# A change to a kernel

A Trainium2 kernel in raw Bass. Each change is traced through the code before it is run; then its result is given, and at the end why.

## The inputs

From the reference program:

~~~python
kernel_name = 'mk_vit_tower_d2_tok_img1024_r4_e45bf7'
~~~

The reference program's inputs, by name, type and shape:

~~~text
x: float32 [32, 3, 96, 96]
L0_tok_W_lin: float32 [256, 768]
L0_tok_b_lin: float32 [256]
L0_tok_class_token: float32 [1, 1, 256]
L0_tok_position_embeddings: float32 [1, 37, 256]
L0_attn_wq: float32 [16, 64, 256]
L0_attn_wk: float32 [16, 64, 256]
L0_attn_wv: float32 [16, 64, 256]
L0_attn_wo: float32 [256, 1024]
L0_ffn_w1: float32 [256, 1024]
L0_ffn_b1: float32 [1024]
L0_ffn_w2: float32 [1024, 256]
L0_ffn_b2: float32 [256]
L1_attn_Wq: float32 [256, 1024]
L1_attn_Wk: float32 [256, 1024]
L1_attn_Wv: float32 [256, 1024]
L1_attn_Wo: float32 [1024, 256]
L1_attn_bo: float32 [256]
L1_ffn_gate_weight: float32 [8, 256]
L1_ffn_w1: float32 [8, 1024, 256]
L1_ffn_b1: float32 [8, 1024]
L1_ffn_w2: float32 [8, 256, 1024]
L1_ffn_b2: float32 [8, 256]
~~~

## The kernel

This version passes the check below. Parts that the changes do not touch are left out, as marked.

~~~python
from contextlib import ExitStack
import concourse.bass as bass
from concourse import mybir
F32 = mybir.dt.float32
F32R = mybir.dt.float32r
BF16 = mybir.dt.bfloat16
I32 = mybir.dt.int32
ALU = mybir.AluOpType
ACT = mybir.ActivationFunctionType
AX_X = mybir.AxisListType.X
P = 128
B, C, IMG, PATCH = 32, 3, 96, 16
SIDE = IMG // PATCH
TOK = SIDE * SIDE + 1
D = 256
KD = D // P
KF = C * PATCH * PATCH // P
HEADS, DH = 16, 64
HD = HEADS * DH
KO = HD // P
FF = 1024
KH = FF // P
E = 8
TOPK = 4 * 256 * 6
NLOG = B * TOK * E
GI = 3
GW = GI * TOK + 1
MASK_ROWS = TOK + GI
NG = -(-B // GI)
NTOK = [min(GI, B - g * GI) * TOK for g in range(NG)]
T = (NG - 1) * GW + NTOK[-1]
GC = 3
CW = GC * GW
# ... lines 34 to 43 stand in the diff
LAST = [max(u for u in range(NUNIT) if UNITS[u][0] == c) for c in range(NC)]
LN_ORDER = [(0, 0)] + [(i + n, j) for i in (0, 2) for c in range(NC) for n, j in ((0, c + 1), (1, c - 1))
                       if 0 <= j < NC] + [(1, NC - 1), (2, 0), (3, NC - 1)]
LN_ORDER.sort(key=lambda nc: (nc[0] // 2, 2 * (nc[1] - 1) + 4 * (nc[0] % 2) + nc[0] % 2))
LN_WHOLE = ((0, 0), (1, NC - 1), (2, 0), (3, NC - 1))
EPS = 1e-5
UNIT = 256.0
MAGIC = 1.5 * 2.0 ** 23
KNOT = 64.0
MAGIC_F = MAGIC / KNOT
MAGIC_Y = MAGIC / UNIT
MAGIC_F_BITS = 0x48400000
KNOT_BITS = int(KNOT) - 1
BL = 32
BIG = 3.4028234663852886e38
S_POS = 0
S_CLS = S_POS + KD * TOK
S_BLIN = S_CLS + KD
S_BO = S_BLIN + KD
S_B1F = S_BO + KD
S_B2F = S_B1F + KH
S_B1M = S_B2F + KD
S_B2M = S_B1M + E * KH
S_GATE = S_B2M + KD * E
S_END = S_GATE + KD * E
# ... lines 69 to 72 left out
def vit_tower(nc, x, w_lin, weights, small, ident_in, mask_in, b1_in, out):
    with ExitStack() as ctx:
# ... lines 75 to 78 left out
        h = sb("h", [P, KD, T])
        xn = sb("xn", [P, 2, KD, T], F32R)
# ... lines 81 to 84 left out
        ffs = sb("ffs", [P, 6, CW])
        w2f = sb("w2f", [P, PIECE])
        vbuf = sb("vbuf", [P, 2, HD])
        probs = sb("probs", [P, 4, QH * GW])
        probsT = sb("probsT", [P, 2, QH * GW])
# ... lines 90 to 93 left out
        prm = sb("prm", [P, S_END])
        addT = sb("addT", [P, KD, TOK])
        gateT = sb("gateT", [P, NG * GW], F32R)
        b1r = gateT[:, 0:FF]
        gateR = gateT[:, 0:2 * KD * GROWS].rearrange("p (a k e) -> p a k e", a=2, k=KD)
        one_r = sb("one_r", [P, 1], F32R)
        pick = sb("pick", [P, E], F32R)
        ident = sb("ident", [P, P])
        maska = sb("maska", [P, 2, GW])
        mean_w = sb("mean_w", [P, P])
        c_eps = sb("c_eps", [P, 1])
        c_magic = sb("c_magic", [P, 1])
        c_knot0 = sb("c_knot0", [P, 1])
        c_knot1 = sb("c_knot1", [P, 1])
        negmax = sb("negmax", [P, 4 * QH])
        sums = sb("sums", [P, 4 * QH])
        rsum = sb("rsum", [P, 4 * QH])
        count = sb("count", [P, 2])
        sign = sb("sign", [P, 1])
        rank = sb("rank", [P, 1])
        kth = sb("kth", [P, 1])
        found = sb("found", [P, 1], I32)
# ... lines 116 to 122 stand in the diff
        BD = [bank["D0"], bank["D1"]]
        BS = [bank["S0"], bank["S1"]]
        BT = [bank["T0"], bank["T1"]]
        BO = [bank["O0"], bank["O1"]]
        BH = BD + BS
        BF = BS + BD
        BJ = BD + [BO[1]]
        BLN = BT[1]
        small_in = sem("small_in")
        mats_in = sem("mats_in")
        raw_in = [sem("raw_in0"), sem("raw_in1")]
        patch_in = [sem(f"patch_in{n}") for n in range(NC - 1)]
        high_ready = sem("high_ready")
        x0_in = sem("x0_in")
        v0_in = sem("v0_in")
        w_in = sem("w_in")
        w_high = sem("w_high")
# ... lines 140 to 151 left out
        h_set = sem("h_set")
# ... lines 153 to 199 left out
        gt_high = sem("gt_high")
# ... lines 201 to 228 left out
        def piece_place(i):
            if i == 0:
                return [wslot[:, WSLOTS - 1, k, 0:KF * D] for k in range(2)]
            if i < FIRST_W:
                c = i - 1
                return [hid[:, c % 2, k, 0:KF * CHUNKS[c][1]] for k in range(2)]
# ... lines 235 to 252 left out
        def w_half(t, k):
            n = KF * D // 2
            return t[:, k * n:(k + 1) * n]
        def x0_half(t, k):
            n = KF * CHUNKS[0][1] // 2
            return t[:, k * n:(k + 1) * n]
        def piece_size(i):
            return KF * D if i == 0 else KF * CHUNKS[i - 1][1] if i < FIRST_W else PIECE
        def place_free(i):
            if i < FIRST_W:
                return (emb_mm, KD * (i - 2)) if i >= 3 else None
            j = i - FIRST_W
            if j < WSLOTS - 1:
                return None
            return [(emb_mm, KD * NC),
                    (qk_mm[0], 16 * NC - 4), None, (qk_mm[0], 16 * NC), (v_mm[0], NUNIT), (out_mm[0], KD * NC),
                    (ff1_mm, KH * NC), (qk_mm[1], 16 * NC - 4), (qk_mm[1], 16 * NC), (v_mm[1], NUNIT),
                    (out_mm[1], KD * NC),
                    ][j - 3] if j < 14 else ((m1_mm, m2_mm)[j % 2], (KH, KD)[j % 2] * NC * ((j - 14) // 2 + 1))
        W_QKVO = [0, 6]
        W_FF, W_MOE = 4, 10
        def weight(j, k, width):
            return wslot[:, slot(j), k, :].rearrange("p (a n) -> p a n", n=width)
        def wait_weight(eng, j):
            eng.wait_ge(*piece_split(FIRST_W + j))
        def v_half(u):
# ... lines 279 to 284 stand in the diff
                return t[:, 2 * k * CW:2 * (k + 1) * CW].rearrange("p (i n) -> p i n", i=2)
            if p % 3 == 0:
                three = [ffs[:, 2 * k:2 * k + 2, :] for k in range(3)]
            elif p % 3 == 1:
                three = ([pair(probs[:, :, :].rearrange("p s n -> p (s n)"), k) for k in range(2)]
                         + [pair(probsT[:, :, :].rearrange("p s n -> p (s n)"), 0)])
            else:
                flat = vbuf[:, :, :].rearrange("p s n -> p (s n)")
                three = [pair(flat, k) for k in range(3)]
            return [t[:, :, 0:w] for t in three]
        def ff_rows(p):
            c, m = 2 * p // KH, 2 * p % KH
            return work[:, KH * (c % 2) + m:KH * (c % 2) + m + 2, 0:CHUNKS[c][1]]
        def moe_add(pool, e, c, dc):
            a, w = MCHUNKS[c]
            j = (e * NC + c) * KD + dc
            pool.wait_ge(m_y, j + 1)
            if j >= KD * NC:
                pool.wait_ge(h_moe, j - KD * NC + 1)
            nc.gpsimd.tensor_tensor(h[:, dc, a:a + w], h[:, dc, a:a + w], moe_y(j)[:, 0:w],
                                    ALU.add).then_inc(h_moe, 1)
        def moe_first(pool, j):
            c, dc = j // KD, j % KD
            a, w = MCHUNKS[c]
# ... lines 309 to 313 left out
            nc.gpsimd.tensor_tensor(h[:, dc, a:a + w], h[:, dc, a:a + w], y, ALU.add).then_inc(h_moe, 1)
        SPREAD = [(e, c) for e in [1, 0] + list(range(2, E)) for c in range(NC)]
# ... lines 316 to 322 left out
        def moe_hid(s, k):
            j, m, w = s // KH, s % KH, MCHUNKS[s // KH % NC][1]
# ... lines 325 to 334 left out
        def out_pair(nt):
            return BO[0][:, 0:QH * GW].rearrange("p (m n) -> p m n", n=GW)[:, :, 0:nt]
        def halves(n, c):
            return sum((n, k) not in LN_WHOLE for k in range(c + 1))
# ... lines 339 to 343 left out
        def place_in_half(u):
            c, half, g = UNITS[u]
            return GROUPS[c].index(g), len(GROUPS[c])
# ... lines 347 to 374 left out
        def job_bank(kind, i):
            return BJ[JOB[kind, i] % 3]
        def out_bank(l, i):
            return BT[0] if (l, i) == (0, KD * NC - 1) else job_bank("out", i)
        def job_bank_free(l, kind, i):
            j = JOB[kind, i] - 3
# ... lines 381 to 391 left out
        def _(sp):
            for i in range(NPIECE):
# ... lines 394 to 404 left out
                elif i < FIRST_W:
                    a, w = CHUNKS[i - 1]
# ... lines 407 to 410 left out
                if i == 0:
                    n, w0 = KF // 2, CHUNKS[0][1]
# ... lines 413 to 422 left out
                if i == 1:
                    sp.dma_start(prm[:, :], small).then_inc(small_in, 16)
                if i == 2:
                    sp.dma_start(ident[:, :], ident_in).then_inc(mats_in, 16)
# ... lines 427 to 429 left out
            for c, (a, w) in enumerate(MCHUNKS):
                sp.wait_ge(h_moe, KD * NC * (E - 1) + KD * (c + 1))
# ... lines 432 to 434 left out
        def _(pool):
            nc.gpsimd.memset(mean_w[:, :], 1.0 / D).then_inc(consts, 1)
# ... lines 437 to 442 left out
            def split(i):
# ... lines 444 to 446 left out
                high, low = piece_place(i)
                nc.gpsimd.tensor_tensor(low, piece_raw(i), high.bitcast(F32), ALU.subtract).then_inc(pool_split, 1)
            def normalise(l):
                for q in range(2 * NUNIT):
                    nt, k = NTOK[UNITS[q // 2][2]], QH * (q % 4)
# ... lines 452 to 459 left out
            for e in range(1, E):
# ... lines 461 to 466 left out
        def split_products(pe, psum, w, xs, n, last_sem, between=None, first=True):
            k = 0
            for i in range(n):
                (wh, wl), (xh, xl) = w(i), xs(i)
                for a, b in ((wh, xh), (wh, xl), (wl, xh)):
                    mm = pe.matmul(psum, a, b, start=(first and k == 0), stop=(k == 3 * n - 1))
# ... lines 473 to 475 left out
            mm.then_inc(last_sem, 1)
        @block.tensor
        def _(pe):
            def hidden(slot, kk, a, w):
                return [hid[:, slot, k, kk * CW + a:kk * CW + a + w] for k in range(2)]
            def normed(kk, sl):
                return [xn[:, k, kk, sl] for k in range(2)]
            def embed_part(c, dc, ks, first, last):
                a, w = CHUNKS[c]
                wl = [wslot[:, WSLOTS - 1, k, 0:KF * D].rearrange("p (a n) -> p a n", n=D) for k in range(2)]
                for i in ks:
                    (wh, ww) = [t[:, i, dc * P:(dc + 1) * P] for t in wl]
                    (xh, xl) = [hid[:, c % 2, k, i * w:(i + 1) * w] for k in range(2)]
                    for a, b in ((wh, xh), (wh, xl), (ww, xh)):
                        mm = pe.matmul(BD[dc][:, 0:w], a, b, start=first, stop=(last and i == KF - 1 and a is ww))
                        first = False
                if last:
                    mm.then_inc(emb_mm, 1)
            def embed(c, dc):
                if dc == 0:
                    pe.wait_ge(*piece_split(1 + c))
                pe.wait_ge(h_set, KD * (c - 1) + dc + 1)
# ... lines 498 to 504 stand in the diff
                    n0, c0 = before(n, c)
                    pe.wait_ge(ln_out[n0], c0 + 1)
                if not whole:
                    pe.matmul(BLN[:, 0:w], mean_w[:, :], sq[:, 0, 0:w], start=True,
                              stop=True).then_inc(ln_mean[n], 1)
                    return
                for k in range(KD):
                    mm = pe.matmul(BLN[:, 0:w], mean_w[:, :], h[:, k, a:a + w],
# ... lines 513 to 519 stand in the diff
                    pe.matmul(BLN[:, 0:w], mean_w[:, :], sq[:, 0, 0:w], start=True,
                              stop=True).then_inc(ln_var[n], 1)
                    return
                for k in range(KD):
                    mm = pe.matmul(BLN[:, 0:w], mean_w[:, :], sq[:, k, 0:w],
                                   start=(k == 0), stop=(k == KD - 1))
# ... lines 526 to 532 stand in the diff
                split_products(pe, ROUTER_BANK[c][0:GROWS, 0:w],
                               lambda i: [gateR[:, k, i, :] for k in range(2)],
# ... lines 535 to 542 stand in the diff
                a, w = CHUNKS[c]
                if m == 0:
                    pe.wait_ge(ln_out[1], c + 1)
                if s == 0:
                    wait_weight(pe, W_FF)
                    pe.wait_ge(b1_ready, 3)
                    pe.wait_ge(s_exp[0], 2 * QH * NUNIT)
                elif s == 2:
                    pe.wait_ge(*job_bank_free(0, "out", KD * NC - 1))
                elif s == 3:
                    pe.wait_ge(v_dve[0], NUNIT)
                elif s >= 4:
                    pe.wait_ge(ff_t, s - 3)
                pe.matmul(BF[s % 4][:, 0:w], b1r[:, m * P:(m + 1) * P], one_r[:, 0:1].to_broadcast([P, w]), start=True, stop=False)
                split_products(pe, BF[s % 4][:, 0:w],
                               lambda i: [weight(W_FF, k, FF)[:, i, m * P:(m + 1) * P] for k in range(2)],
                               lambda i: normed(i, slice(a, a + w)), KD, ff1_mm, first=False)
            def ff_down(c, dc):
                a, w = CHUNKS[c]
# ... lines 562 to 567 left out
                w2 = w2f[:, :].rearrange("p (a n) -> p a n", n=D)
                for i in range(KH):
                    mm = pe.matmul(BO[dc][:, 0:w], w2[:, i, dc * P:(dc + 1) * P],
                                   work[:, KH * (c % 2) + i, 0:w], start=(i == 0), stop=(i == KH - 1))
                mm.then_inc(ff2_mm, 1)
            def attention(l, n):
                q_w, k_w, v_w, o_w = (W_QKVO[l] + i for i in range(4))
                def take_bank(kind, i):
                    if job_bank_free(l, kind, i):
                        pe.wait_ge(*job_bank_free(l, kind, i))
                def keep_busy(kind, i, n):
                    take_bank(kind, i)
                    for _ in range(n):
                        pe.matmul(job_bank(kind, i)[:, 0:P], mean_w[:, :], mean_w[:, :], start=True, stop=True)
                def project_qk(i):
                    c, row = i // 16, qk_row(i)
                    a, w = CHUNKS[c]
# ... lines 585 to 591 left out
                    split_products(pe, job_bank("qk", i)[:, 0:w],
                                   lambda k: [weight(wj, p, HD)[:, k, mc * P:(mc + 1) * P] for p in range(2)],
                                   lambda k: normed(k, slice(a, a + w)), KD, qk_mm[l])
                def project_v(u):
# ... lines 596 to 599 left out
                    split_products(pe, job_bank("v", u)[0:NTOK[g], :],
                                   lambda i: normed(i, cols(g)),
                                   lambda i: [weight(v_w, k, HD)[:, i, half * 512:(half + 1) * 512]
                                              for k in range(2)], KD, v_mm[l])
                def scores(u):
                    c, half, g = UNITS[u]
                    nt, a = NTOK[g], g * GW - CHUNKS[c][0]
# ... lines 607 to 612 left out
                    for i in range(QH):
                        for r in range(2):
                            m = QH * half + i
                            rows = slice(r * DH, (r + 1) * DH)
                            mm = pe.matmul(BS[r][0:nt, i * GW:i * GW + nt],
                                           work[rows, m, a:a + nt], work[rows, KO + m, a:a + nt],
                                           start=True, stop=True, skip_group_check=True)
                    mm.then_inc(s_mm[l], 1)
                def transposes(q):
                    nt = NTOK[UNITS[q // 2][2]]
# ... lines 623 to 625 left out
                    for i in range(QH):
                        mm = pe.transpose(BT[0][0:nt, i * GW:i * GW + nt],
                                          probs[0:nt, q % 4, i * GW:i * GW + nt], ident[0:nt, 0:nt])
                    mm.then_inc(t_mm[l], 1)
                def values(u):
                    c, half, g = UNITS[u]
                    nt = NTOK[g]
# ... lines 633 to 636 left out
                    for i in range(QH):
                        for r in range(2):
                            k = 2 * i + r
                            mm = pe.matmul(BO[0][r * DH:(r + 1) * DH, i * GW:i * GW + nt],
                                           v_half(u)[0:nt, k * DH:(k + 1) * DH],
                                           probsT[0:nt, r, i * GW:i * GW + nt], start=True, stop=True,
                                           skip_group_check=True)
                    mm.then_inc(o_mm[l], 1)
                def project_out(c, dc):
                    a, w = CHUNKS[c]
# ... lines 647 to 653 left out
                    split_products(pe, out_bank(l, KD * c + dc)[:, 0:w],
                                   lambda i: [weight(o_w, k, D)[:, i, dc * P:(dc + 1) * P] for k in range(2)],
# ... lines 656 to 745 left out
            def sum_counts(i):
                pe.wait_ge(cnt_ready, i + 1)
                pe.matmul(BT[1][:, 0:1], mean_w[:, :], count[:, i % 2:i % 2 + 1], start=True,
                          stop=True).then_inc(cnt_mm, 1)
            def moe_up(e, c):
                a, w = MCHUNKS[c]
# ... lines 752 to 755 left out
                for m in range(KH):
# ... lines 757 to 763 left out
                    split_products(pe, BH[s % 4][:, 0:w],
                                   lambda i: [weight(W_MOE + 2 * e, k, FF)[:, i, m * P:(m + 1) * P] for k in range(2)],
                                   lambda i: normed(i, slice(a, a + w)), KD, m1_mm)
# ... lines 767 to 783 left out
            def spread_gate(i):
                e, c = SPREAD[i]
                a, w = MCHUNKS[c]
# ... lines 787 to 791 left out
                pe.matmul(BT[i % 2][:, 0:w], pick[:, e:e + 1].to_broadcast([P, P]), gateT[:, a:a + w],
                          start=True, stop=True).then_inc(gb_mm, 1)
            def moe_down(e, c):
                a, w = MCHUNKS[c]
# ... lines 796 to 799 left out
                for dc in range(KD):
                    if j >= 1:
                        pe.wait_ge(m_y, KD * (j - 1) + dc + 1)
                    split_products(pe, BO[dc][:, 0:w],
                                   lambda i: [weight(W_MOE + 2 * e + 1, k, D)[:, i, dc * P:(dc + 1) * P]
# ... lines 805 to 809 left out
            steps = [(e, c) for e in range(E) for c in range(NC)]
# ... lines 811 to 816 left out
        def _(act):
            def high_part(i):
                landed(act, i)
                if place_free(i):
                    act.wait_ge(*place_free(i))
                nc.scalar.activation(piece_place(i)[0], piece_raw(i), ACT.Copy).then_inc(high_ready, 1)
            act.wait_ge(w_in, 16)
            nc.scalar.activation(w_half(piece_place(0)[0], 0), w_half(piece_raw(0), 0), ACT.Copy).then_inc(w_high, 1)
            act.wait_ge(x0_in, 16)
            nc.scalar.activation(x0_half(piece_place(1)[0], 0), x0_half(piece_raw(1), 0), ACT.Copy).then_inc(x0_high, 1)
            landed(act, 0)
            nc.scalar.activation(w_half(piece_place(0)[0], 1), w_half(piece_raw(0), 1), ACT.Copy).then_inc(high_ready, 1)
            landed(act, 1)
            nc.scalar.activation(x0_half(piece_place(1)[0], 1), x0_half(piece_raw(1), 1), ACT.Copy).then_inc(high_ready, 1)
            high_part(2)
            nc.scalar.preload_act_table_set("natural_log_exp_and_others")
            high_part(3)
# ... lines 834 to 847 stand in the diff
                    act.wait_ge(ln_out[n0], c0 + 1)
                nc.scalar.activation(rt[:, 0:w], BLN[:, 0:w], ACT.Ln,
                                     bias=c_eps[:, 0:1]).then_inc(ln_ln[n], 1)
                act.wait_ge(ln_ln[n], c + 1)
                nc.scalar.activation(rs[:, 0:w], rt[:, 0:w], ACT.Exp, scale=-0.5).then_inc(ln_rs[n], 1)
            def attention(l):
                def move_q(i):
                    w, row = CHUNKS[i // 16][1], qk_row(i)
                    act.wait_ge(qk_mm[l], i + 1)
                    nc.scalar.activation(work[:, row, 0:w], job_bank("qk", i)[:, 0:w], ACT.Copy,
                                         scale=DH ** -0.5 if row < KO else 1.0).then_inc(qk_act[l], 1)
                def exps(q):
                    nt = NTOK[UNITS[q // 2][2]]
                    for i in range(QH):
                        k = QH * (q % 4) + i
                        act.wait_ge(s_max[l], QH * q + i + 1)
                        nc.scalar.activation(probs[0:nt, q % 4, i * GW:i * GW + nt],
                                             probs[0:nt, q % 4, i * GW:i * GW + nt], ACT.Exp,
                                             bias=negmax[0:nt, k:k + 1], scale=-1.0,
                                             accum_out=sums[0:nt, k:k + 1]).then_inc(s_exp[l], 1)
                def high_out(u):
                    c, half, g = UNITS[u]
                    nt, a = NTOK[g], g * GW - CHUNKS[c][0]
# ... lines 871 to 906 left out
            def ff_load(s):
# ... lines 908 to 911 left out
                nc.scalar.activation(v, BF[s % 4][:, 0:CHUNKS[s // KH][1]], ACT.Identity,
                                     bias=c_magic[:, 0:1], scale=UNIT).then_inc(ff_t, 1)
            def ff_knots(p):
# ... lines 915 to 918 left out
                nc.scalar.activation(y0, y1, ACT.Gelu, bias=c_knot0[:, 0:1], scale=1.0 / UNIT).then_inc(ff_y0, 1)
                act.wait_ge(ff_y0, p + 1)
                nc.scalar.activation(y1, y1, ACT.Gelu, bias=c_knot1[:, 0:1], scale=1.0 / UNIT).then_inc(ff_y1, 1)
# ... lines 922 to 942 left out
            def spread(i):
                e, c = SPREAD[i]
                w = MCHUNKS[c][1]
# ... lines 946 to 948 left out
                nc.scalar.activation(moe_gate(e, c)[:, 0:w], BT[i % 2][:, 0:w], ACT.Copy).then_inc(gb_act, 1)
            for s in range(E * NC * KH):
                e, c, m = s // (NC * KH), s // KH % NC, s % KH
                w = MCHUNKS[c][1]
                if s in (2 * KH, 3 * KH):
                    high_part(FIRST_W + W_MOE + s // KH)
                if e >= 1 and e + 1 < E and c in (1, 2) and m == 0:
# ... lines 956 to 959 left out
                bias = prm[:, S_B1M + e * KH + m:S_B1M + e * KH + m + 1]
                nc.scalar.activation(moe_g(s)[:, 0:w], BH[s % 4][:, 0:w], ACT.Gelu_apprx_tanh,
                                     bias=bias).then_inc(m_gelu, 1)
                if s // KH >= 2:
                    act.wait_ge(m2_mm, KD * (s // KH - 1))
                nc.scalar.activation(moe_hid(s, 0), BH[s % 4][:, 0:w], ACT.Gelu_apprx_tanh,
                                     bias=bias).then_inc(m_high, 1)
# ... lines 967 to 969 left out
        def _(dve):
            done = [0]
            def tick(ins):
                done[0] += 1
                ins.then_inc(dve_line, 1)
                return done[0]
            def link(ins):
                dve.wait_ge(dve_line, tick(ins))
            def low_part(i):
                dve.wait_ge(high_ready, i + 1)
                high, low = piece_place(i)
                nc.vector.tensor_tensor(low, piece_raw(i), high.bitcast(F32), ALU.subtract).then_inc(start_split, 1)
            def low_quarter(i, k):
                dve.wait_ge(high_ready, i + 1 - past(i))
                high, low = piece_place(i)
                sl = slice(k * PIECE // SPLITS, (k + 1) * PIECE // SPLITS)
                nc.vector.tensor_tensor(low[:, sl], piece_raw(i)[:, sl], high.bitcast(F32)[:, sl],
                                        ALU.subtract).then_inc(dve_split if k == SPLITS - 1 else dve_part, 1)
            def set_h(c, dc):
                dve.wait_ge(emb_mm, KD * c + dc + 1)
                for g in GROUPS[c]:
                    ni = NTOK[g] // TOK
                    a = g * GW - CHUNKS[c][0]
                    ins = nc.vector.tensor_tensor(
                        h[:, dc, cols(g)].rearrange("p (i n) -> p i n", n=TOK),
                        BD[dc][:, a:a + NTOK[g]].rearrange("p (i n) -> p i n", n=TOK),
# ... lines 996 to 1002 stand in the diff
                    dve.wait_ge(ln_out[n0], c0 + 1)
                mean = BLN[:, 0:w].rearrange("p (a n) -> p a n", a=1).to_broadcast([P, KD, w])
# ... lines 1005 to 1030 stand in the diff
                link(nc.vector.tensor_tensor(x2, x2, rb, ALU.mult))
                link(nc.vector.tensor_copy(xn[:, 0, :, a:a + w], x2))
                nc.vector.tensor_tensor(xn[:, 1, :, a:a + w], x2, xn[:, 0, :, a:a + w].bitcast(F32),
                                        ALU.subtract).then_inc(ln_out[n], 1)
            def finish(n, c):
                apply(n, c, newton(n, c))
            def low_x0(k):
                dve.wait_ge(*((high_ready, 2) if k else (x0_high, 1)))
                high, low = piece_place(1)
                nc.vector.tensor_tensor(x0_half(low, k), x0_half(piece_raw(1), k), x0_half(high.bitcast(F32), k),
                                        ALU.subtract).then_inc(start_split if k else x0_low, 1)
            def low_w(k):
                dve.wait_ge(*((high_ready, 1) if k else (w_high, 1)))
                high, low = piece_place(0)
                nc.vector.tensor_tensor(w_half(low, k), w_half(piece_raw(0), k), w_half(high.bitcast(F32), k),
                                        ALU.subtract).then_inc(start_split if k else w_low, 1)
            low_w(0)
# ... lines 1048 to 1051 left out
            pos = prm[:, S_POS:S_CLS].rearrange("p (k n) -> p k n", k=KD)
            for k in range(KD):
                nc.vector.tensor_scalar(addT[:, k, 1:TOK], pos[:, k, 1:TOK], prm[:, S_BLIN + k:S_BLIN + k + 1],
                                        None, ALU.add).then_inc(params, 1)
            nc.vector.tensor_tensor(addT[:, :, 0], pos[:, :, 0], prm[:, S_CLS:S_BLIN], ALU.add).then_inc(params, 1)
            nc.vector.memset(pick[:, :].bitcast(F32), 0.0).then_inc(gt_pick, 1)
            nc.vector.memset(h[:, :, 0:(NG - 1) * GW].rearrange("p k (g n) -> p k g n", n=GW)[:, :, :, GW - 1:GW],
# ... lines 1059 to 1072 left out
            low_part(FIRST_W)
            set_h(3, 0)
            set_h(3, 1)
            low_part(FIRST_W + 1)
            def clear_gaps():
                dve.wait_ge(emb_mm, KD * NC)
                nc.vector.memset(
                    hid[:, :, :, :].rearrange("p s k (m n) -> p (s k m) n", n=GW)[:, :, GW - 1:GW].bitcast(F32), 0.0)
            def prepare():
                dve.wait_ge(gt_pick, 1)
                for row in (0, DH):
                    ins = nc.vector.tensor_copy(pick[row:row + E, :], ident[row:row + E, row:row + E])
                ins.then_inc(gt_pick, 1)
                dve.wait_ge(consts, 7)
                for row in (0, BL):
                    nc.vector.tensor_copy(b1r[row:row + 1, :], b1row[row:row + 1, :]).then_inc(b1_ready, 1)
                dve.wait_ge(b1_ready, 2)
# ... lines 1090 to 1096 stand in the diff
                dve.wait_ge(ff1_mm, KH * NC)
                nc.vector.memset(gateT[:, :].bitcast(F32), 0.0).then_inc(params, 1)
                dve.wait_ge(params, 4)
                gate_w = prm[:, S_GATE:S_END].rearrange("p (k e) -> p k e", k=KD)
                for row in (0, DH):
                    ins = nc.vector.tensor_copy(gateR[:, 0, :, row:row + E], gate_w)
                ins.then_inc(params, 1)
                dve.wait_ge(params, 5)
                for row in (0, DH):
                    ins = nc.vector.tensor_tensor(gateR[:, 1, :, row:row + E], gate_w,
                                                  gateR[:, 0, :, row:row + E].bitcast(F32), ALU.subtract)
                ins.then_inc(params, 1)
            def attention(l):
                def move_v(u):
                    c, half, g = UNITS[u]
                    dve.wait_ge(v_mm[l], u + 1)
                    if u >= 4:
                        dve.wait_ge(o_mm[l], u - 3)
                    nc.vector.tensor_copy(v_half(u)[0:NTOK[g], :], job_bank("v", u)[0:NTOK[g], :]).then_inc(v_dve[l], 1)
                def row_max(q):
                    nt = NTOK[UNITS[q // 2][2]]
# ... lines 1118 to 1122 left out
                    for i in range(QH):
                        k = QH * (q % 4) + i
                        nc.vector.tensor_tensor_reduce(
                            probs[0:nt, q % 4, i * GW:i * GW + nt], BS[q % 2][0:nt, i * GW:i * GW + nt],
                            maska[0:nt, l, 0:nt], -1.0, BIG, ALU.add, ALU.min,
                            negmax[0:nt, k:k + 1]).then_inc(s_max[l], 1)
                def invert_sums(q):
                    nt, k = NTOK[UNITS[q // 2][2]], QH * (q % 4)
                    dve.wait_ge(s_exp[l], QH * (q + 1))
                    nc.vector.reciprocal(rsum[0:nt, k:k + QH], sums[0:nt, k:k + QH]).then_inc(s_inv[l], 1)
                def move_t(q):
                    nt = NTOK[UNITS[q // 2][2]]
                    dve.wait_ge(t_mm[l], q + 1)
                    if q >= 2:
                        dve.wait_ge(o_mm[l], q // 2)
                    nc.vector.tensor_copy(
                        probsT[0:nt, q % 2, :].rearrange("p (h n) -> p h n", h=QH)[:, :, 0:nt],
                        BT[0][0:nt, 0:QH * GW].rearrange("p (h n) -> p h n", h=QH)[:, :, 0:nt],
                    ).then_inc(t_dve[l], 1)
                def low_out(u):
                    c, half, g = UNITS[u]
                    nt, a = NTOK[g], g * GW - CHUNKS[c][0]
                    dve.wait_ge(o_high[l], u + 1)
                    nc.vector.tensor_tensor(heads_out(1, c, half, a, nt), out_pair(nt),
                                            heads_out(0, c, half, a, nt).bitcast(F32),
                                            ALU.subtract).then_inc(o_low[l], 1)
                def add_out(c, dc):
                    a, w = CHUNKS[c]
                    dve.wait_ge(out_mm[l], KD * c + dc + 1)
                    ps = out_bank(l, KD * c + dc)
# ... lines 1153 to 1161 stand in the diff
                else:
                    for k in range(SPLITS):
                        low_quarter(FIRST_W + 8, k)
                add_halves(*ln_due(l, 0))
                for u in range(NUNIT + 2):
                    due = out_due(u)
                    if u < NUNIT:
                        row_max(2 * u)
                    if 0 <= u - 1 < NUNIT:
                        move_t(2 * u - 2)
                    if u < NUNIT:
                        row_max(2 * u + 1)
                    if l == 0 and NUNIT - 2 <= u < NUNIT:
                        low_quarter(FIRST_W + W_FF, 3 * (u - (NUNIT - 2)))
                    if u < NUNIT:
                        invert_sums(2 * u)
                    if 0 <= u - 1 < NUNIT:
# ... lines 1179 to 1242 left out
            def ff_sum(p):
                v, dy, y0 = ff_bufs(p)
                dve.wait_ge(ff_lin, p + 1)
                nc.vector.tensor_tensor(y0, y0, v, ALU.add).then_inc(ff_q, 1)
            def ff_round(p):
# ... lines 1248 to 1252 left out
                nc.vector.tensor_scalar(ff_rows(p), y0, MAGIC_Y, MAGIC_Y, ALU.add, ALU.subtract).then_inc(ff_hid, 2)
            def ff_out1(c, dc):
                a, w = CHUNKS[c]
                dve.wait_ge(ff2_mm, KD * c + dc + 1)
                t = probs[:, :, :].rearrange("p s n -> p (s n)")[:, 4 * CW:4 * CW + w]
                nc.vector.tensor_scalar(t, BO[dc][:, 0:w], prm[:, S_B2F + dc:S_B2F + dc + 1], MAGIC_Y, ALU.add,
                                        ALU.add).then_inc(ff2_ev, 1)
                dve.wait_ge(ff2_ev, KD * c + dc + 1)
                nc.vector.scalar_tensor_tensor(h[:, dc, a:a + w], t, MAGIC_Y, h[:, dc, a:a + w], ALU.subtract,
                                               ALU.add).then_inc(h_ff, 1)
# ... lines 1263 to 1307 left out
            full = (NG - 1) * E
            def start_search():
                dve.wait_ge(log_mm, NC)
                link(nc.vector.tensor_copy(logits[0:NTOK[0], 0:full], BT[0][0:NTOK[0], 0:full]))
                link(nc.vector.tensor_copy(logits[0:NTOK[-1], full:], BT[0][0:NTOK[-1], full:NG * E]))
                link(nc.vector.memset(found[:, :], 0))
            def search(i):
# ... lines 1315 to 1318 left out
                if i > 0:
                    bit = 31 - i
                    link(nc.vector.tensor_scalar(tryb[:, :], found[:, :], 1 << bit, None, ALU.bitwise_or))
                src, than = (logits, 0.0) if i == 0 else (keys, tryb[:, 0:1].bitcast(F32))
                nc.vector.tensor_scalar(below, src[:, :], than, None, ALU.is_lt, ALU.add,
                                        accum_out=count[:, i % 2:i % 2 + 1]).then_inc(cnt_ready, 1)
            def judge(i):
                bit = 31 - i
                dve.wait_ge(cnt_mm, i + 1)
                total = BT[1][:, 0:1]
                if i == 0:
                    link(nc.vector.tensor_scalar(sign[:, :], total, TOPK / D, -2.0, ALU.is_ge, ALU.mult))
                    link(nc.vector.tensor_scalar(sign[:, :], sign[:, :], 1.0, None, ALU.add))
                    link(nc.vector.tensor_scalar(rank[:, :], sign[:, :], (2 * TOPK - NLOG - 1) / (2 * D),
                                                 (NLOG + 1) / (2 * D), ALU.mult, ALU.add))
                    for rows, a, b in ((NTOK[0], 0, full), (NTOK[-1], full, NG * E)):
                        link(nc.vector.tensor_scalar(keys[0:rows, a:b], logits[0:rows, a:b], sign[0:rows, 0:1],
                                                     None, ALU.mult))
                else:
                    link(nc.vector.tensor_scalar(newb[:, :], total, rank[:, 0:1], float(1 << bit), ALU.is_lt,
                                                 ALU.mult))
                    link(nc.vector.tensor_tensor(found[:, :], found[:, :], newb[:, :], ALU.bitwise_or))
            def gate():
                link(nc.vector.tensor_scalar(kth[:, :], found[:, :].bitcast(F32), sign[:, 0:1], None, ALU.mult))
                nc.vector.scalar_tensor_tensor(logT, logT, kth[0:GROWS, 0:1], logT, ALU.is_ge,
# ... lines 1344 to 1353 stand in the diff
                dve.wait_ge(m_gelu, s + 1)
                dve.wait_ge(m_high, s + 1)
                nc.vector.tensor_tensor(moe_hid(s, 1), moe_g(s)[:, 0:w], moe_hid(s, 0).bitcast(F32),
                                        ALU.subtract).then_inc(m_hid, 1)
            def moe_out(e, c):
                for dc in range(KD):
                    moe_out1(e, c, dc)
            def moe_out1(e, c, dc):
                w = MCHUNKS[c][1]
                j = (e * NC + c) * KD + dc
                dve.wait_ge(m2_mm, j + 1)
                if e == 0:
                    nc.vector.tensor_scalar(moe_y0(j)[:, 0:w], BO[dc][:, 0:w],
                                            prm[:, S_B2M + dc * E:S_B2M + dc * E + 1], None,
                                            ALU.add).then_inc(m_y, 1)
                    return
                dve.wait_ge(gb_act, PLACE[e, c] + 1)
                if j >= KD * NC + 4:
                    dve.wait_ge(h_moe, j - 3)
                nc.vector.scalar_tensor_tensor(
                    moe_y(j)[:, 0:w], BO[dc][:, 0:w], prm[:, S_B2M + dc * E + e:S_B2M + dc * E + e + 1],
                    moe_gate(e, c)[:, 0:w], ALU.add, ALU.mult).then_inc(m_y, 1)
# ... lines 1376 to 1378 left out
            steps = [(e, c) for e in range(E) for c in range(NC)]
            for s in range(E * NC * KH):
                n, m = s // KH, s % KH
                if n >= NC and n + NC < E * NC:
# ... lines 1383 to 1414 left out
def layout(i):
    import numpy as np
    def rows(a):
        k = a.shape[0] // P
        return a.reshape(k, P, -1).transpose(1, 0, 2).reshape(P, -1)
    i = {k: np.asarray(v) for k, v in i.items()}
    col = np.array([g * GW + t for g in range(NG) for t in range(NTOK[g])])
    patch = np.array([c for n, c in enumerate(col) if n % TOK])
    px = i["x"].reshape(B, C, SIDE, PATCH, SIDE, PATCH).transpose(1, 3, 5, 0, 2, 4).reshape(C * PATCH * PATCH, -1)
    xt = np.zeros((C * PATCH * PATCH, T), np.float32)
    xt[:, patch] = px
    a = {"x": xt.reshape(KF, P, T).transpose(1, 0, 2), "w_lin": rows(i["L0_tok_W_lin"].T)}
    a["attn0"] = np.stack([rows(i[f"L0_attn_w{n}"].reshape(HD, D).T) for n in "qkv"]
                          + [rows(i["L0_attn_wo"].T)])
    a["ffn"] = np.stack([rows(i["L0_ffn_w1"]), rows(i["L0_ffn_w2"])])
    a["attn1"] = np.stack([rows(i[f"L1_attn_W{n}"]) for n in "qkvo"])
    w1, w2 = i["L1_ffn_w1"], i["L1_ffn_w2"]
    a["moe"] = np.stack([rows(w.T) for e in range(E) for w in (w1[e], w2[e])])
    a["small"] = np.concatenate(
        [rows(i["L0_tok_position_embeddings"][0].T)]
        + [rows(v.reshape(-1, 1)) for v in (i["L0_tok_class_token"], i["L0_tok_b_lin"], i["L1_attn_bo"],
                                            i["L0_ffn_b1"], i["L0_ffn_b2"])]
        + [rows(i["L1_ffn_b1"][e].reshape(-1, 1)) for e in range(E)]
        + [rows(i["L1_ffn_b2"].T), rows(i["L1_ffn_gate_weight"].T)], axis=1)
    t = np.arange(GW)
    r = np.arange(P)[:, None]
    other = t[None, :] // TOK != r // TOK
    late = t[None, :] > r
# ... lines 1443 to 1461 stand in the diff
~~~

## The check

Each version is built for the chip and then run in the instruction-level simulator with its race detector on. The run must end, and the outputs must be finite and agree with the reference within bounds. A version can fail by a data race, a semaphore race, a deadlock, NaN or inf, wrong values, a read of memory that it has not written, or a refusal by the build. The simulator fills memory that was never written with NaN and refuses most reads of bytes that still belong to an earlier tile. The race detector takes semaphore waits and drains, with what follows from them, as order. Queue order serves between TensorE's matmuls and transposes, except in the row-tile case below; on another engine it does not order a compute instruction's write after an earlier compute instruction's read, whatever the distance. It also counts as data races, when nothing orders them, two engines on one PSUM bank and 32-partition quadrant, reads included; two matmuls from different row tiles of one tiling mode into one bank and quadrant; and two Pool instructions in which different Q7 cores both read or both write the same 16 partitions, the cores being counted from each operand's start partition. A wait on an engine's compute instruction covers its earlier compute instructions. Most reads of SBUF or PSUM bytes last written under another tensor's name are refused, padding included.

## Change 1, to the kernel above

~~~diff
--- before.py
+++ after.py
@@ -34,10 +34,15 @@
 NC = -(-NG // GC)
 CHUNKS = [(c * CW, min(CW, T - c * CW)) for c in range(NC)]
 GROWS = DH + E
-MW = 2 * -(-T // (2 * NC))
-MCHUNKS = [(c * MW, min(MW, T - c * MW)) for c in range(NC)]
+TC = B * TOK
+MW = 2 * -(-TC // (2 * NC))
+MCHUNKS = [(c * MW, min(MW, TC - c * MW)) for c in range(NC)]
 TM = GI * TOK
 GROUPS = [list(range(c * GC, min((c + 1) * GC, NG))) for c in range(NC)]
+PACKED = [(GROUPS[c][0] * TM, sum(NTOK[g] for g in GROUPS[c])) for c in range(NC)]
+RCUT = [a // 2 * 2 for a, w in PACKED] + [TC]
+RCHUNKS = [(RCUT[c], RCUT[c + 1] - RCUT[c]) for c in range(NC)]
+TURNED = [[g for g in range(NG) if RCUT[c] < g * TM + NTOK[g] <= RCUT[c + 1]] for c in range(NC)]
 QH = 4
 UNITS = [(c, half, g) for c in range(NC) for half in range(2) for g in GROUPS[c]]
 NUNIT = len(UNITS)
@@ -116,7 +121,7 @@
         tryb = sb("tryb", [P, 1], I32)
         newb = sb("newb", [P, 1], I32)
         logits, keys, below = (probsT[:, 0, i * NG * E:(i + 1) * NG * E] for i in range(3))
-        logT = ffs[0:GROWS, :, :].rearrange("p s n -> p (s n)")[:, 0:T]
+        logT = ffs[0:GROWS, :, :].rearrange("p s n -> p (s n)")[:, 0:TC]
         b1row = ffs[0:BL + 1, :, :].rearrange("p s n -> p (s n)")[:, 0:FF]
         bank = {n: ctx.enter_context(nc.psum_tensor(n, [P, 512], F32))
                 for n in ("D0", "D1", "S0", "S1", "T0", "T1", "O0", "O1")}
@@ -279,6 +284,10 @@
             return vbuf[:, u // 2 % 2, u % 2 * 512:(u % 2 + 1) * 512]
         def cols(g):
             return slice(g * GW, g * GW + NTOK[g])
+        def packed(g):
+            return slice(g * TM, g * TM + NTOK[g])
+        def span(n, c):
+            return PACKED[c] if n == 3 else CHUNKS[c]
         def ff_bufs(p):
             w = CHUNKS[2 * p // KH][1]
             def pair(t, k):
@@ -498,7 +507,7 @@
                 embed_part(c, dc, range(KF), True, True)
             NORMED = [h_set, h_attn[0], h_ff, h_attn[1]]
             def mean(n, c):
-                a, w = CHUNKS[c]
+                a, w = span(n, c)
                 whole = (n, c) in LN_WHOLE
                 pe.wait_ge(*((NORMED[n], KD * (c + 1)) if whole else (ln_sum[n], halves(n, c))))
                 if before(n, c):
@@ -513,7 +522,7 @@
                                    start=(k == 0), stop=(k == KD - 1))
                 mm.then_inc(ln_mean[n], 1)
             def variance(n, c):
-                a, w = CHUNKS[c]
+                a, w = span(n, c)
                 whole = (n, c) in LN_WHOLE
                 pe.wait_ge(*((ln_sq[n], c + 1) if whole else (ln_sum2[n], halves(n, c))))
                 if not whole:
@@ -526,7 +535,7 @@
                 mm.then_inc(ln_var[n], 1)
             ROUTER_BANK = [BO[0], BT[0], BS[1], BO[1]]
             def router(c):
-                a, w = CHUNKS[c]
+                a, w = RCHUNKS[c]
                 if c == 0:
                     pe.wait_ge(params, 6)
                 pe.wait_ge(ln_out[3], c + 1)
@@ -535,8 +544,8 @@
                                lambda i: normed(i, slice(a, a + w)), KD, lt_mm)
             def turn_logits(c):
                 pe.wait_ge(lt_out, max(c, 1) + 1)
-                for g in GROUPS[c]:
-                    mm = pe.transpose(BT[0][0:NTOK[g], g * E:(g + 1) * E], logT[0:E, cols(g)], ident[0:E, 0:E])
+                for g in TURNED[c]:
+                    mm = pe.transpose(BT[0][0:NTOK[g], g * E:(g + 1) * E], logT[0:E, packed(g)], ident[0:E, 0:E])
                 mm.then_inc(log_mm, 1)
             def ff_up1(s):
                 c, m = s // KH, s % KH
@@ -834,14 +843,14 @@
             act.wait_ge(consts, 7)
             act.wait_ge(small_in, 16)
             def square(n, c):
-                w = CHUNKS[c][1]
+                w = span(n, c)[1]
                 act.wait_ge(ln_xc[n], c + 1)
                 if before(n, c):
                     n0, c0 = before(n, c)
                     act.wait_ge(ln_var[n0], c0 + 1)
                 nc.scalar.activation(sq[:, :, 0:w], xc[:, :, 0:w], ACT.Square).then_inc(ln_sq[n], 1)
             def inv_root(n, c):
-                w = CHUNKS[c][1]
+                w = span(n, c)[1]
                 act.wait_ge(ln_var[n], c + 1)
                 if before(n, c):
                     n0, c0 = before(n, c)
@@ -996,7 +1005,7 @@
                         addT[:, dc:dc + 1, :].to_broadcast([P, ni, TOK]), ALU.add)
                 ins.then_inc(h_set, 1)
             def center(n, c):
-                a, w = CHUNKS[c]
+                a, w = span(n, c)
                 dve.wait_ge(ln_mean[n], c + 1)
                 if before(n, c):
                     n0, c0 = before(n, c)
@@ -1005,26 +1014,26 @@
                 nc.vector.tensor_tensor(xc[:, :, 0:w], h[:, :, a:a + w], mean,
                                         ALU.subtract).then_inc(ln_xc[n], 1)
             def add_halves(n, c):
-                a, w = CHUNKS[c]
+                a, w = span(n, c)
                 dve.wait_ge((h_set, h_attn[0], h_ff, h_attn[1])[n], KD * (c + 1))
                 n0, c0 = before(n, c)
                 dve.wait_ge(ln_var[n0], c0 + 1)
                 nc.vector.tensor_tensor(sq[:, 0, 0:w], h[:, 0, a:a + w], h[:, 1, a:a + w],
                                         ALU.add).then_inc(ln_sum[n], 1)
             def add_squares(n, c):
-                w = CHUNKS[c][1]
+                w = span(n, c)[1]
                 dve.wait_ge(ln_sq[n], c + 1)
                 nc.vector.tensor_tensor(sq[:, 0, 0:w], sq[:, 0, 0:w], sq[:, 1, 0:w],
                                         ALU.add).then_inc(ln_sum2[n], 1)
             def newton(n, c):
-                w = CHUNKS[c][1]
+                w = span(n, c)[1]
                 dve.wait_ge(ln_rs[n], c + 1)
                 r, t = rs[:, 0:w], rt[:, 0:w]
                 link(nc.vector.scalar_tensor_tensor(t, BLN[:, 0:w], EPS, r, ALU.add, ALU.mult))
                 link(nc.vector.scalar_tensor_tensor(t, t, -0.5, r, ALU.mult, ALU.mult))
                 return tick(nc.vector.scalar_tensor_tensor(r, t, 1.5, r, ALU.add, ALU.mult))
             def apply(n, c, root):
-                a, w = CHUNKS[c]
+                a, w = span(n, c)
                 dve.wait_ge(dve_line, root)
                 x2 = xc[:, :, 0:w]
                 rb = rs[:, 0:w].rearrange("p (a n) -> p a n", a=1).to_broadcast([P, KD, w])
@@ -1090,7 +1099,7 @@
                 low = b1r[BL:BL + 1, :]
                 nc.vector.tensor_tensor(low, b1row[BL:BL + 1, :], low.bitcast(F32), ALU.subtract).then_inc(b1_ready, 1)
             def move_logits(c):
-                a, w = CHUNKS[c]
+                a, w = RCHUNKS[c]
                 dve.wait_ge(lt_mm, c + 1)
                 nc.vector.tensor_copy(logT[:, a:a + w], (BO[0], BT[0], BS[1], BO[1])[c][0:GROWS, 0:w]).then_inc(lt_out, 1)
             def prepare_gates():
@@ -1153,9 +1162,20 @@
                     if l == 0:
                         ins = nc.vector.tensor_tensor(h[:, dc, a:a + w], ps[:, 0:w], h[:, dc, a:a + w], ALU.add)
                     else:
+                        b = PACKED[c][0]
+                        full = w // GW * GW
+                        def grid(t, at):
+                            return t[:, at:at + full].rearrange("p (g n) -> p g n", n=GW)[:, :, 0:TM]
+                        bias = prm[:, S_BO + dc:S_BO + dc + 1]
+                        n = full // GW * TM
                         ins = nc.vector.scalar_tensor_tensor(
-                            h[:, dc, a:a + w], ps[:, 0:w], prm[:, S_BO + dc:S_BO + dc + 1],
-                            h[:, dc, a:a + w], ALU.add, ALU.add)
+                            h[:, dc, b:b + n].rearrange("p (g n) -> p g n", n=TM), grid(ps, 0), bias,
+                            grid(h[:, dc, :], a), ALU.add, ALU.add)
+                        if full < w:
+                            link(ins)
+                            ins = nc.vector.scalar_tensor_tensor(
+                                h[:, dc, b + n:b + n + w - full], ps[:, full:w], bias,
+                                h[:, dc, a + full:a + w], ALU.add, ALU.add)
                     ins.then_inc(h_attn[l], 1)
                 if l == 0:
                     clear_gaps()
@@ -1344,10 +1364,10 @@
                                                ALU.mult).then_inc(gt_gate, 1)
             def gate_high():
                 dve.wait_ge(gt_gate, 1)
-                nc.vector.tensor_copy(gateT[0:GROWS, 0:T], logT).then_inc(gt_high, 1)
+                nc.vector.tensor_copy(gateT[0:GROWS, 0:TC], logT).then_inc(gt_high, 1)
             def gate_low():
                 dve.wait_ge(gt_high, 1)
-                low = gateT[DH:GROWS, 0:T]
+                low = gateT[DH:GROWS, 0:TC]
                 nc.vector.tensor_tensor(low, logT[DH:GROWS, :], low.bitcast(F32), ALU.subtract).then_inc(gt_ready, 1)
             def moe_low(s):
                 w = MCHUNKS[s // KH % NC][1]
@@ -1443,19 +1463,19 @@
     a["b1"] = i["L0_ffn_b1"].reshape(1, FF)
     a["ident"] = np.eye(P, dtype=np.float32)
     a["mask"] = np.stack([np.where(late | other, -1e30, 0.0), np.where(other, -1e30, 0.0)], axis=1).astype(np.float32)
-    return {f"in_{k}": np.ascontiguousarray(v) for k, v in a.items()}, col
+    return {f"in_{k}": np.ascontiguousarray(v) for k, v in a.items()}
 def kernel(**inputs):
     import concourse.bacc as bacc
     from concourse.bass_utils import run_bass_kernel_spmd
-    arrays, col = layout(inputs)
+    arrays = layout(inputs)
     nc = bacc.Bacc("TRN2", target_bir_lowering=False, num_devices=1,
                    dynamic_dma_scratch_size=512)
     args = {n: nc.dram_tensor(n, a.shape, F32, kind="ExternalInput").ap() for n, a in arrays.items()}
-    out = nc.dram_tensor("out", (P, KD, T), F32, kind="ExternalOutput").ap()
+    out = nc.dram_tensor("out", (P, KD, TC), F32, kind="ExternalOutput").ap()
     weights = [args[f"in_{name}"][i] for name in ("attn0", "ffn", "attn1", "moe")
                for i in range(arrays[f"in_{name}"].shape[0])]
     vit_tower(nc, args["in_x"], args["in_w_lin"], weights, args["in_small"], args["in_ident"],
               args["in_mask"], args["in_b1"], out)
     r = run_bass_kernel_spmd(nc, [arrays], core_ids=[0])
     got = r.results[0]["out"]
-    return got.transpose(2, 1, 0).reshape(T, D)[col].reshape(B, TOK, D)
+    return got.transpose(2, 1, 0).reshape(B, TOK, D)
~~~

### Trace

1. Hunks in order.
- Constants: adds `TC`, `PACKED`, `RCUT`, `RCHUNKS`, `TURNED`; `MW` and `MCHUNKS` come from `TC`.
- `logT` view of `ffs`: width `TC`.
- Helpers `packed(g)`, `span(n, c)`.
- PE `mean`, `variance`: `span` on `h`, `sq`, `BLN`.
- `router`: `RCHUNKS` on `xn`, `ROUTER_BANK`.
- `turn_logits`: `TURNED`, `packed` on `logT`, `BT[0]`, `lt_out`, `log_mm`.
- ACT `square`, `inv_root`: `span` widths.
- DVE `center`, `add_halves`, `add_squares`, `newton`, `apply`: `span`.
- `move_logits`: `RCHUNKS`.
- `add_out`, l=1: writes `h` packed, reads it gapped; optional second instruction after `link`; `h_attn[1]`.
- `gate_high`, `gate_low`: width `TC`.
- Host: `out` is `(P, KD, TC)`, `col` dropped.

2. Numbers. TOK=37, GW=112, TM=111, NG=11, NTOK = ten times 111 then 74, T=1194, CW=336, NC=4. CHUNKS = (0,336), (336,336), (672,336), (1008,186). TC=1184, MW=296, MCHUNKS = (0,296), (296,296), (592,296), (888,296); before the change MW was 300. PACKED = (0,333), (333,333), (666,333), (999,185). RCUT = 0, 332, 666, 998, 1184. RCHUNKS = (0,332), (332,334), (666,332), (998,186). Group ends are 111, 222, 333, 444, 555, 666, 777, 888, 999, 1110, 1184, so TURNED = [0,1], [2,3,4,5], [6,7], [8,9,10]: each group once, none empty.

3. Values of `add_out`, l=1. For c=0..2: w=336, full=336, n=333, no tail. Group g moves from g·112 to g·111. For c=3: full=112, n=111, so 1008..1118 goes to 999..1109. The tail reads `h[1120:1194]` and `ps[112:186]` and writes `h[1110:1184]`, 74 columns each. The packed layout matches `packed(g)`. `h_attn[l]` is still raised once per call, by the last instruction.

4. Overlap inside one instruction: does it read columns it has overwritten? The destination lies 0 to 10 columns below the source, the direction an ascending stream gets right. The Trainium skill, "VectorE: DVE Perf Modes", warns that partial overlap breaks in the two-port mode, which needs a single source held in SBUF. This instruction has two tensor inputs, one in PSUM, so that mode cannot engage. Whether the builder checks such overlap, the Trainium skill does not say. One PSUM input only, and `bias` and `h` start at partition 0: the operands are legal.

5. Overlap between neighbouring `add_out` calls on DVE, same dc. Call c=1 writes from 333; call c=0 read up to 224+110=334. Call c=2 writes from 666; call c=1 read 560..670. Call c=3 writes from 999; call c=2 read 896..1006. Each is a write after an earlier read on the same engine, new with this change, and queue order does not cover it. The tail writes 1110..1118, which the first part read; `link(ins)` closes that one. Does a wait stand between calls c and c+1?

6. Inside `add_out` the only printed wait before the first instruction is `dve.wait_ge(out_mm[l], KD * c + dc + 1)`. That orders call c if the PE had waited on a later DVE instruction first. Any DVE wait on a later DVE instruction also covers it: `link` in `newton` and `apply`, `dve.wait_ge(ln_out[n0], c0 + 1)` in `center`, and the `h_attn[1]` wait in `add_halves(3, c)`. Units of one chunk number six (four for c=3), so whole attention steps separate the calls for c<3. In `row_max`, `invert_sums` waits on `s_exp`, and ACT's `exps` waits on `s_max`, raised by a later DVE `row_max`. That chain covers an earlier `add_out(c)` once one attention step has run before `add_out(c+1)`. For c=2 to 3 the same holds if call 2 is issued inside the `u` loop by `out_due`; in LN_ORDER (3,2) precedes (3,3), and `add_halves(3,2)` waits for `h_attn[1] >= 6`. The lines that place these calls are left out.

7. Other readers of the shifted columns. Norm (2,c) reads `h` in the gapped chunk c: `center`, `add_halves`, and PE `mean` for (2,0). Call c+1 writes the last 3, 6 or 9 columns of chunk c. The projection of chunk c+1 needs `xn` from norm (2,c+1), which follows (2,c) in LN_ORDER and waits `ln_out[n0]`; `out_mm` carries that order to the write. Norm (3,c) reads PACKED[c], all written by call c, after `h_attn[1] >= KD*(c+1)`. Closed by that wait.

8. `xn` written by `apply(3,c)` at PACKED[c]. The range 0..332 lies inside gapped chunk 0. The range 333..665 touches chunks 0 and 1, 666..998 touches 1 and 2. Never a later chunk, since each packed end is at or below the gapped end. The readers of those columns are the q, k and v projections of chunks up to c, done before `out_mm` of chunk c, which `add_out` waits for. Writes by `apply(2, ·)` to a later chunk cannot land on packed data for the same reason. No hazard from the shift.

9. Router. RCHUNKS[c] ends at 332, 666, 998, 1184; PACKED up to c ends at 333, 666, 999, 1184, so `pe.wait_ge(ln_out[3], c + 1)` covers every column read. Starts and widths are all even for the float32r operands, as the old 336 and 186 were; widths fit one bank. MoE chunks of 296 are even too. MCHUNKS[c] ends at 296, 592, 888, 1184, at or below the packed ends, so a wait by chunk index still suffices; those waits in `moe_up` are left out.

10. `turn_logits(c)` waits `lt_out >= max(c,1)+1`. c=0 reads to 222 with 666 moved; c=1 to 666 with 666 moved; c=2 to 888 with 998; c=3 to 1184 with 1184. All inside. `BT[0]` is router bank 1, emptied at `lt_out >= 2`, before any transpose writes it. Could a transpose meet a DVE read of `BT[0]`? `start_search` waits `log_mm >= NC`, and four increments remain. `logits` keeps its 11×8 shape; no gap columns enter the count.

11. Gates. `logT` 0..1183 is fully written by the four `move_logits`; `gate_high` and `gate_low` use 0..TC, and `spread_gate` reads at most 1184. The odd widths 333 and 185 in `mean` and `variance` use plain F32 operands, and `apply` writes float32r from DVE at element-aligned offsets. The output DMA walks MCHUNKS, which tile 0..1184, and packed order is image-major, matching `reshape(B, TOK, D)`; its body is left out.

12. Forecast. No printed line shows a certain fault. The riskiest new access is the packed write of `add_out(c+1)` over columns that `add_out(c)` read, most of all c=2 to 3. It is closed by the `h_attn[1]` wait in `add_halves(3, c)` or by the `s_max` to `s_exp` chain, provided these fall between the calls. A data race there is the possible alternative, a build refusal of the partial overlap a lesser one. The version should pass.

Verdict before the run: it passes the check (chance of passing: 72 in 100).

### Result

The version passed the check. It also gave the right result on a Trainium2 chip.

## Why change 1 passed

A near version failed with a data race:

~~~text
RaceCondition: Single-core race (core 0)
WRITE(h) without proper synchronization with prior op READ(h) which is DVE instruction #1297, but this WRITE is only synchronized with DVE instructions through #1293.
Prior Instruction I-12530 : DVE TensorScalarPtr wait:S[out_mm1]>=7 out=[dt.float32@h_set+999:[[2388, 128], [1, 111]]] in=[dt.float32@O1_set:[[512, 128], [1, 111]], dt.float32@prm_set+78:[[186, 128], [1, 1]], dt.float32@h_set+1008:[[2388, 128], [1, 111]]] op0=AluOpType.add reverse0=False op1=AluOpType.add reverse1=False apply_transpose=False is_tensor_scalar_addr=False is_scalar_tensor_tensor=True is_tensor_tensor_scan=False negate_second_output=False 
[cut]
~~~

From that version to this one:

~~~diff
--- before.py
+++ after.py
@@ -1173,4 +1173,5 @@
                             grid(h[:, dc, :], a), ALU.add, ALU.add)
                         if full < w:
+                            link(ins)
                             ins = nc.vector.scalar_tensor_tensor(
                                 h[:, dc, b + n:b + n + w - full], ps[:, full:w], bias,
~~~

The riskiest place is the last chunk in `add_out` for l=1, where `h` is rewritten from the gapped layout into the packed one. For c=3, CHUNKS gives (1008,186), so `full`=112, `n`=111 and `b`=999. The first instruction reads `h` columns 1008..1118 and writes 999..1109. The tail writes `h[:, dc, b + n:b + n + w - full]`, columns 1110..1183, so 1110..1118 are written after the first instruction read them, on the same engine.

The rule comes from the check's description: outside TensorE, queue order does not order a compute instruction's write after an earlier compute instruction's read; a semaphore wait does. `link(ins)` raises `dve_line` on the first instruction and waits for it before the tail.

The near version lacks only that line. Its message names the prior read as I-12530: output `h_set+999`, input `h_set+1008`, 111 columns, waiting `out_mm1>=7`, which is `KD * c + dc + 1` for c=3, dc=0. The read is DVE #1297, and the write is synchronized only through #1293. The writing instruction is cut from the message, but the tail writes 1110..1118 of the columns that I-12530 reads, and in the near version no wait stands between the two. Whether that version would give wrong values on a chip: not run. Before the change a single instruction wrote the same columns it read, so no such pair existed.

The trace in hindsight. Step 5 decided it: the tail writes 1110..1118, which the first part read, and `link(ins)` closes that. Step 12 ranked the overlap between calls c and c+1 as riskiest, whereas the near version's race lies inside call c=3. The numbers of the trace recount correctly. One sentence of step 4 is false: the Trainium skill, "VectorE: DVE Perf Modes", does speak of a build check, namely that the compiler back end treats partial overlap as invalid whenever a two-port mode could engage, which step 4 itself rules out for this instruction. Step 6 also misplaces `invert_sums`: it is a function of its own, called after `row_max`, not inside it. Step 6 rested on left-out lines that place the `add_out` calls, step 9 on the `moe_up` waits, step 11 on the output DMA body. The pass settles that the calls are ordered for the race detector and that the build accepts the partial overlap of step 4.

To carry over. When a change repacks a buffer in place with shifted columns and splits the work over several VectorE instructions, list each instruction's read and write ranges. Wherever a later write covers an earlier read, look for a semaphore wait between the two.
